# A change to a kernel

A Trainium2 kernel in raw Bass. Each change is traced through the code before it is run; then its result is given, and at the end why.

## The inputs

From the reference program:

~~~python
kernel_name = 'mk_prb_d2_jaxref_r8_4517a7'
~~~

The reference program's inputs, by name, type and shape:

~~~text
L0_attn_h: float32 [16, 256, 128]
L0_attn_Wqvk: float32 [128, 384]
L0_attn_Wo: float32 [128, 128]
L0_ffn_router_w: float32 [8, 128]
L0_ffn_router_b: float32 [8]
L0_ffn_W: float32 [8, 128, 256]
L0_ffn_V: float32 [8, 128, 256]
L0_ffn_W_out: float32 [8, 256, 128]
L1_attn_Wq: float32 [8, 16, 16]
L1_attn_Wk: float32 [8, 16, 16]
L1_attn_Wv: float32 [8, 16, 16]
L1_attn_W1: float32 [128, 128]
L1_attn_W2: float32 [128, 128]
L1_attn_gn_w: float32 [128]
L1_attn_gn_b: float32 [128]
L1_ffn_Wr: float32 [128, 8]
L1_ffn_br: float32 [8]
L1_ffn_W1: float32 [8, 128, 512]
L1_ffn_b1: float32 [8, 512]
L1_ffn_W2: float32 [8, 512, 128]
L1_ffn_b2: float32 [8, 128]
~~~

## The kernel

This version passes the check below. Parts that the changes do not touch are left out, as marked.

~~~python
from contextlib import ExitStack
import concourse.bass as bass
from concourse import mybir
F32 = mybir.dt.float32
F32R = mybir.dt.float32r
BF16 = mybir.dt.bfloat16
U32 = mybir.dt.uint32
ALU = mybir.AluOpType
ACT = mybir.ActivationFunctionType
AX = mybir.AxisListType
ds = bass.ds
P = 128
B, S, D = 16, 256, 128
N = B * S
NT = N // P
TB = S // P
EPS = 1e-5
H0, HD0 = 16, 8
# ... lines 19 to 26 left out
CLEARS = 8
# ... lines 28 to 31 left out
GH = 4
G0 = B * H0 // GH
G1 = B * H1 // GH
MIDDLE = 39
GPB0 = H0 // GH
RING = 8
# ... lines 38 to 41 left out
FIND = 21
# ... lines 43 to 50 left out
SLOT_ROWS = 64
# ... lines 52 to 61 left out
def build(nc, a, out):
    ctx = ExitStack()
    with ctx:
        def sb(name, shape, dt=F32, where=ctx):
            return where.enter_context(nc.sbuf_tensor(name, shape, dt))
# ... lines 67 to 72 left out
        ident = sb("ident", [P, P])
# ... lines 74 to 79 left out
        before = sb("before", [P, P], BF16)
# ... lines 81 to 98 left out
        era = ExitStack()
        w1_raw = sb("w1_raw", [P, 2 * P + PROJ1], where=era)
        y_top = sb("y_top", [P, NT, D], where=era)
        v_all = sb("v_all", [P, NT, H0 + 1, HD0], where=era)
# ... lines 103 to 123 left out
        which = sb("which", [P, 2, ST], where=era)
# ... lines 125 to 132 left out
        y_sb = y_more[:, 0:ST, :]
        act_s = sb("act_s", [P, 2, FH0], where=era)
        act_t = sb("act_t", [P, 2, FH0], where=era)
        act_g = sb("act_g", [P, 2, 2, FH0], where=era)
# ... lines 137 to 143 stand in the diff
        k_st = sb("k_st", [P, PAIRS, GH, S], BF16, where=era)
        qk_p = sb("qk_p", [P, 4, PARTS0, S], BF16, where=era)
        qk_rest = sb("qk_rest", [P, 2, 2, S], where=era)
        with ExitStack() as part:
# ... lines 148 to 150 left out
        with ExitStack() as part:
            stats1 = sb("stats1", [P, NT, 6], where=part)
            o_ring = sb("o_ring", [P, 2, S], where=part)
            probs = sb("probs", [P, HELD, 3, 512], where=part)
# ... lines 155 to 158 left out
        era = ExitStack()
# ... lines 160 to 178 left out
                xn1_ring = sb("xn1_ring", [P, 2, TB, D], where=sub)
# ... lines 180 to 197 left out
        ps = ctx.enter_context(nc.psum_tensor("ps", [P, 8, 512], F32))
        x_in = [sem(f"x_in{c}") for c in range(len(ARRIVE) - 1)]
        w_in, late_in, experts_in = sem("w_in"), sem("late_in"), sem("experts_in")
        zeroed = sem("zeroed")
# ... lines 202 to 206 left out
        rstd_ready = sem("rstd_ready")
        xn_ready = sem("xn_ready")
        xn_second = sem("xn_second")
# ... lines 210 to 218 left out
        early_done, early_max, late_done, late_max = (sem(n) for n in ("early_done", "early_max", "late_done", "late_max"))
        early_left, st_right = sem("early_left"), sem("st_right")
        mtr_done, mneg_done = sem("mtr_done"), sem("mneg_done")
        mrow_in = [sem(f"mrow_in{r}") for r in range(4)]
        early_cut, late_cut = sem("early_cut"), sem("late_cut")
        st_done, exp_done, pv_done, o_evac = sem("st_done"), sem("exp_done"), sem("pv_done"), sem("o_evac")
        o_turned, wv_put, wv_mm = sem("o_turned"), sem("wv_put"), sem("wv_mm")
        inverted = sem("inverted")
        v_here = sem("v_here")
        rden_done = sem("rden_done")
        wvn_done, wo_mm, at_put, x_attn, x1_done = (sem(n) for n in ("wvn_done", "wo_mm", "at_put", "x_attn", "x1_done"))
# ... lines 230 to 257 left out
        def num(g): return g[0] * RING + g[1]
        def div(g, by): return g[0] * (RING // by) + g[1] // by
        def plus(g, k): return g[0], g[1] + k
        def at(g, size): return g[1] % size
        def known(g): return isinstance(g[0], int)
        def run_groups(slot, middle=None, tail=0):
            for n in range(G0 + tail):
# ... lines 265 to 268 left out
            for s in range(B + 1 + TAIL1):
                step(s)
        def pair_added(b):
# ... lines 272 to 279 stand in the diff
            return (g[1] - after) // 2 % 2
        def past(g, n):
            return not known(g) or num(g) >= n
        def due(g, after):
            if (g[1] - after) % 2 or not past(g, after) or known(g) and num(g) - after >= 2 * B:
                return None
            return div(plus(g, -after), 2)
        def within(g, total):
            return not known(g) or num(g) < total
# ... lines 289 to 319 left out
        EARLY, LATE = slice(0, NT * 3 // 4), slice(NT * 3 // 4, NT)
        TAIL0 = 6
        LAST = G0 + TAIL0 - 1
# ... lines 323 to 327 left out
        def ps_qk(u): return ps[:, 4 * u + 1, :]
        def ps_v(u): return ps[:, 4 * u + 3, 0:TB * (D + E)].rearrange("p (t c) -> p t c", t=TB)
        def ps_s(c): return ps[:, c, :]
# ... lines 331 to 337 stand in the diff
        ps_slots = ps[0:SLOT_ROWS, 7, S:S + 2 * SLOT_TILES]
        def ps_count(n): return ps[:, 7, n * S:(n + 1) * S]
        by_expert = [P, NT, E]
# ... lines 341 to 344 left out
        def _(sp):
# ... lines 346 to 373 left out
            sp.wait_ge(zeroed, 2)
            for u in range(2):
                sp.dma_start(k_st[u * HALF + R0:u * HALF + R0 + 1, :, :, :].rearrange("o r n t -> o (r n t)").rearrange("o (n t) -> o n t", t=P),
                             ones_h[0:PAIRS * GH * S // P, :]).then_inc(ones_row, 16)
            expert_weights = ((w_up, "w_up"), (w_dn, "w_dn"))
            def load_expert(which, e):
                w, name = expert_weights[which]
                sp.dma_start(w[:, ds(e, 1), :, :], a[name][:, ds(e, 1), :, :]).then_inc(experts_in, 16)
# ... lines 382 to 389 left out
            def move_max(g):
                r = at(g, RING)
                sp.wait_ge(mneg_done, num(g) + 1)
# ... lines 393 to 398 left out
            def clear(c):
                rows = y_tok.rearrange("(p r) d -> p (r d)", p=P).rearrange("p (c n k) -> p c n k", c=CLEARS, k=512)
                sp.dma_start(rows[:, c], zero[:, :].unsqueeze(1).broadcast_to([P, 2 * N * D // P // CLEARS // 512, 512])).then_inc(cleared, 16)
            def bring_experts(k, brought):
                sp.wait_ge(y_out, SLOTS // P * 16)
                for c, y in enumerate((y_top, y_more)):
                    sp.dma_start(y[:, ds(k * (NT // 8), NT // 8), :],
                                 y_tok[ds(k * (N // 8) + c * N, N // 8)].rearrange("(t p) d -> p t d", p=P)).then_inc(brought, 16)
            def slot(g):
# ... lines 408 to 417 left out
                if num(g) == 2 * E + 1:
                    sp.wait_ge(zeroed, 6)
# ... lines 420 to 426 left out
                if g[1] % 2 == 1 and within(plus(g, 7), G0):
                    far = plus(g, 7)
                    sp.wait_ge(st_done, num(g) + 1)
                    if at(far, GPB0) == 0:
                        wait_stored(div(far, GPB0))
# ... lines 432 to 436 left out
            def load_raw(name, e, u):
                sp.dma_start(w_raw[:, u, :], a[name][:, ds(e, 1), :].rearrange("p o f -> p (o f)")).then_inc(raw_in[u], 16)
            def load_first(e):
                sp.dma_start(w1_first[:, :], a["w1_first"][:, ds(e, 1), :].rearrange("p o f -> p (o f)")).then_inc(first_in, 16)
# ... lines 441 to 458 left out
            def load_gate(j, e):
                sp.dma_start(gate_b[:, e, :], gate_rows[e:e + 1, ds(j * BLK, BLK)].broadcast_to([P, BLK])).then_inc(gate_in[e], 16)
            def store(j):
                sp.wait_ge(x2_done, j + 1)
                sp.dma_start(out[ds(j * BLK, BLK)].rearrange("(t p) d -> p t d", p=P), x[:, ds(j * TPB, TPB), :]).then_inc(out_done, 16)
# ... lines 464 to 483 left out
        def _(pool):
# ... lines 485 to 487 left out
                pool.sem_inc(qk_stored[v], 16)
            nc.gpsimd.memset(eps[:, :], EPS).then_inc(zeroed, 1)
            nc.gpsimd.memset(ones_h[:, :], 1.0).then_inc(zeroed, 1)
# ... lines 491 to 498 stand in the diff
            def middle_parts(b, v):
                pool.wait_ge(qk_res, b + 1 + CREDIT)
                if not isinstance(b, int) or b >= 1:
# ... lines 502 to 504 left out
            def add_router_bias():
                pool.wait_ge(late_in, LATE_IN * 16)
                pool.wait_ge(v_put, B + CREDIT)
                nc.gpsimd.tensor_tensor(logits0[:, :, :], v_all[:, :, H0, :], rb0[:, :].unsqueeze(1).broadcast_to(by_expert), ALU.add).then_inc(route_p, 1)
            add_router_bias()
# ... lines 510 to 517 stand in the diff
            def weigh_best(c):
                pool.wait_ge(route_d, c + 1)
                nc.gpsimd.tensor_tensor(r_a[:, 1, :, :], r_a[:, 0, :, :], rank_e[:, :].unsqueeze(1).broadcast_to(by_expert), ALU.mult)\
                    .then_inc(route_p, 1)
# ... lines 522 to 529 left out
            def place_choices():
                pool.wait_ge(route_p, 5)
                both = [P, 2, NT, E]
                nc.gpsimd.tensor_tensor(r_a[:, :, :, :], picked[:, :, :, :], rank[:, :, :].unsqueeze(1).broadcast_to(both), ALU.mult).then_inc(route_p, 1)
# ... lines 534 to 539 left out
            def add_experts(b):
                pool.wait_ge(gathered[b // 2 % 2], b // 4 * 32 + 32)
                if b <= 12:
                    pool.wait_ge(x_attn, b + 1)
# ... lines 544 to 559 left out
            def slot(g):
# ... lines 561 to 574 left out
                if g[1] % GPB0 == 2 and past(g, GPB0 + 2) and within(plus(g, GPB0 - 2), G0):
                    pool.wait_ge(pv_done, num(g) - 2)
# ... lines 577 to 607 left out
            def step(b):
# ... lines 609 to 612 left out
                if b >= 1:
                    pool.wait_ge(z_a, b)
                    tiles = z[:, (b - 1) % 2, :, :]
                    nc.gpsimd.tensor_tensor(tiles, tiles, gn_w[:, :].unsqueeze(1).broadcast_to([P, TB, D]), ALU.mult).then_inc(z_b, 1)
# ... lines 617 to 629 left out
            for b in range(B + 1):
# ... lines 631 to 633 left out
                for k in ((0,), (1,), (2, 3), (4,), (5, 6), (7,))[b - 8] if 8 <= b < 14 else ():
                    pool.wait_ge(gates_done, k + 1)
                    tiles = slice(k * (NT // PARTS), (k + 1) * (NT // PARTS))
                    nc.gpsimd.tensor_tensor(order[:, tiles, :, :], order[:, tiles, :, :],
                                            p1[:, tiles, :].unsqueeze(2).broadcast_to([P, NT // PARTS, E, E]), ALU.mult).then_inc(gates_done, 1)
# ... lines 639 to 658 left out
        def _(act):
# ... lines 660 to 671 left out
            def parts0(b, v):
# ... lines 673 to 677 left out
                nc.scalar.activation(qk_p[:, v, 1:7:5, :], ps_qk(u).rearrange("p (c t) -> p c t", c=2), ACT.Copy).then_inc(qk_hi, 1)
                act.wait_ge(v_mm, b + 1 + CREDIT)
                nc.scalar.activation(v_all[:, ds(b * TB, TB), :, :].rearrange("p t h d -> p t (h d)"),
                                     ps_v(u), ACT.Copy).then_inc(v_put, 1)
                if more(b, 3):
                    normalise0(b + 3, (v + 3) % 4)
            act.wait_ge(zeroed, 1)
# ... lines 685 to 692 left out
            nc.scalar.activation(warm[:, :], eps[:, :], ACT.Exp)
            def negate_max(g):
                act.wait_ge(mtr_done, num(g) + 1)
# ... lines 696 to 725 stand in the diff
                    if past(g, 3):
                        act.wait_ge(pv_done, num(g) - 2)
                    nc.scalar.activation(probs[:, at(g, HELD), :, :], ps[:, 3:6, :], ACT.Exp, scale=float(D) ** -0.5)\
                      .then_inc(exp_done, 1)
                if 0 <= num(g) - MARK < 4:
                    mark_tokens(num(g) - MARK)
                if num(g) == G0:
                    deviation1(1, EARLY)
                if num(g) == G0 + 1:
                    act.wait_ge(rstd_ready, B + 2)
                    normalise(0, 0)
                if num(g) == G0 + 2:
                    normalise(1, 1)
                if num(g) == G0 + 3:
                    high_x(0, 0)
                if num(g) == LAST:
# ... lines 742 to 746 left out
            def middle():
                for c in range(SLOTS // 512):
                    act.wait_ge(xgt_mm, c + 1)
                    nc.scalar.activation(xgT[:, c * 512:(c + 1) * 512], ps[:, c, :], ACT.Copy).then_inc(xgt_put, 1)
# ... lines 751 to 769 left out
            def normalise(b, u):
                if not isinstance(b, int) or b >= 7:
                    act.wait_ge(rstd_ready, B + 4)
                for t in range(TB):
                    n = b * TB + t
                    nc.scalar.activation(xn1_ring[:, u, t, :], x[:, ds(n, 1), :].rearrange("p o c -> p (o c)"), ACT.Identity,
                                         bias=shift[:, ds(n, 1)], scale=rstd[:, ds(n, 1)]).then_inc(xn_second, 1)
            def high_x(b, v):
                act.wait_ge(tr_done, B + b + 1)
                nc.scalar.activation(r32(x_hl[:, 0, ds(b * S, S)]), ps_t1(v % 2), ACT.Copy).then_inc(xh_put, 1)
            run_groups(slot, middle, TAIL0)
            def parts(b, v):
                u = v % 2
                act.wait_ge(p1_mm, b + 1 + CREDIT)
                nc.scalar.activation(sg[:, ds(b * TB, TB), :], p1_both(u)[:, :, D + E:PROJ1], ACT.Silu).then_inc(sg_put, 1)
# ... lines 785 to 803 left out
            def halve(b):
# ... lines 805 to 807 left out
                nc.scalar.activation(q_odd[:, b % 2, :], qk1[:, b, 0, :], ACT.Copy, scale=odd_rows[:, 0:1]).then_inc(halved, 1)
            def evacuate1(b):
# ... lines 810 to 812 left out
                nc.scalar.activation(o1[:, :], ps_o1, ACT.Copy).then_inc(o1_evac, 1)
# ... lines 814 to 835 left out
            def step(s):
                if s < B:
                    act.wait_ge(s1_done, s + 1)
                    for i in (2 * s, 2 * s + 1):
                        if i >= 3:
                            act.wait_ge(pv1_done, i - 2)
                        nc.scalar.activation(sc[:, i % 3, :, 2 * P:3 * P].rearrange("p (c x) t -> p c x t", x=2), rectangle(i % 2), ACT.Copy).then_inc(copied, 1)
# ... lines 843 to 848 left out
                if s == B + 2:
                    act.wait_ge(gt_mm, 1)
                    nc.scalar.activation(gT[:, :], ps_o1, ACT.Copy).then_inc(gt_put, 1)
# ... lines 852 to 859 left out
                if s % 2 == 1 and s < B:
                    e = s // 2
                    act.wait_ge(centred, e + 1)
                    nc.scalar.activation(r32(w1_h[:, e, :]), w_raw[:, e % 2, :], ACT.Copy).then_inc(w1_hi, 1)
# ... lines 864 to 873 left out
        def _(dve):
            def moments_of(b, v):
                for t in range(TB):
                    nc.vector.bn_stats(stats[:, v, t, :], x[:, ds(b * TB + t, 1), :].rearrange("p o c -> p (o c)")).then_inc(stats_done, 1)
# ... lines 878 to 884 left out
            def scale_of(b, v):
# ... lines 886 to 889 left out
                nc.vector.reciprocal(rstd[:, some], std[:, some]).then_inc(rstd_ready, 1)
# ... lines 891 to 937 left out
            def mark_best(c):
# ... lines 939 to 942 left out
                nc.vector.tensor_tensor(r_a[:, 0, :, :], here, best[c].unsqueeze(2).broadcast_to(by_expert), ALU.is_equal).then_inc(route_d, 1)
# ... lines 944 to 958 left out
            def count_ahead():
# ... lines 960 to 962 left out
                nc.vector.tensor_tensor_scan(flat[1], carry[:, :, :].rearrange("p e t -> p (e t)"), flat[0], 0.0, ALU.mult, ALU.add).then_inc(route_d, 1)
# ... lines 964 to 973 left out
            def mark_tiles(n):
                some = slice(n * NT // 2, (n + 1) * NT // 2)
                shape = [P, NT // 2, SLOT_TILES]
                nc.vector.tensor_tensor(in_tile[:, some, :], tile_of.rearrange("p c t -> p (c t)")[:, some].unsqueeze(2).broadcast_to(shape),
                                        places[:, CAP // SLOT_ROWS:CAP // SLOT_ROWS + SLOT_TILES].unsqueeze(1).broadcast_to(shape), ALU.is_equal).then_inc(tiles_marked, 1)
            def mark_rows(n):
                some = slice(n * 2 * NT // MARKS, (n + 1) * 2 * NT // MARKS)
                shape = [P, 2 * NT // MARKS, SLOT_ROWS]
                nc.vector.tensor_tensor(of_row[:, some, :], row.rearrange("p c t -> p (c t)")[:, some].unsqueeze(2).broadcast_to(shape),
                                        places[:, 0:SLOT_ROWS].unsqueeze(1).broadcast_to(shape), ALU.is_equal).then_inc(rows_marked, 1)
            def take_slots():
                dve.wait_ge(slots_mm, 1)
                for half in range(2):
                    rows = slice(half * SLOT_ROWS, (half + 1) * SLOT_ROWS)
                    nc.vector.tensor_copy(found[rows, :, :], ps_slots.rearrange("p (u c k) -> p u c k", u=2, k=2)[:, :, :, half]).then_inc(slots_put, 1)
# ... lines 989 to 999 left out
            def take_weights():
                dve.wait_ge(expert_rows, ST * 16)
                nc.vector.tensor_tensor(p_both[:, 0, :], xg[:, :, D], which[:, 0, :], ALU.mult).then_inc(weighted, 1)
                nc.vector.tensor_tensor(p_both[:, 1, :], xg[:, :, D + 1], which[:, 1, :], ALU.mult).then_inc(weighted, 1)
                dve.wait_ge(weighted, 2)
                nc.vector.tensor_tensor(p_slot[:, :], p_both[:, 0, :], p_both[:, 1, :], ALU.add).then_inc(weighted, 1)
            def weigh_experts():
# ... lines 1007 to 1009 left out
                nc.vector.tensor_tensor(pick_p[:, 1, :], r_s[:, 1, 0, :], pick_p[:, 0, :], ALU.mult).then_inc(weights_here, 1)
# ... lines 1011 to 1022 left out
            def row_max_early(g):
                dve.wait_ge(early_done, num(g) + 1)
                first = 3 if ahead_of_all(g) else 0
                nc.vector.tensor_reduce(m8[:, at(g, 2), :, 0], ps[:, first, :].rearrange("p (h k) -> p h k", h=GH), AX.X, ALU.max).then_inc(early_max, 1)
# ... lines 1027 to 1041 left out
            def stats_of(b):
                dve.wait_ge(x1_half, (b + 1) * 2)
                dve.wait_ge(x_attn, b + 1)
                for t in range(b * TB, (b + 1) * TB):
                    nc.vector.bn_stats(stats1[:, t, :], x[:, t, :]).then_inc(x1_done, 1)
            def slot(g):
                n = num(g)
                ahead_of_it = within(plus(g, 2), G0) and n != MIDDLE
                if ahead_of_it:
                    row_max_late(plus(g, 2))
                if n == COUNT:
# ... lines 1053 to 1060 stand in the diff
                    if attention_added(b) == n:
                        add_attention(b)
                if n == FIND + 1:
                    index_out()
# ... lines 1065 to 1087 left out
                if n == G0 + 4:
# ... lines 1089 to 1092 left out
            def shift_of(n, tiles):
                dve.wait_ge(std_ready, B // 2 + n)
                nc.vector.reciprocal(rstd[:, tiles], std[:, tiles]).then_inc(rstd_ready, 1)
                dve.wait_ge(rstd_ready, B + 2 * n - 1)
                nc.vector.scalar_tensor_tensor(out=shift[:, tiles], in0=moments[:, tiles, 0], scalar=-1.0, in1=rstd[:, tiles],
                                               op0=ALU.mult, op1=ALU.mult).then_inc(rstd_ready, 1)
# ... lines 1099 to 1117 stand in the diff
                nc.vector.tensor_tensor(tiles, tiles, ps_at0.rearrange("p (t c) -> p t c", t=TB), ALU.add).then_inc(x_attn, 1)
            def middle():
                row_max((0, MIDDLE + 2))
                take_weights()
                for e in range(E):
# ... lines 1123 to 1125 left out
                    nc.vector.tensor_tensor(act_t[:, :, :].rearrange("p c t -> p (c t)"), ps[:, 2 + e % 2, :],
                                            act_s[:, :, :].rearrange("p c t -> p (c t)"), ALU.mult).then_inc(gate_s, 1)
# ... lines 1128 to 1130 left out
                    nc.vector.tensor_tensor(act_g[:, e % 2, :, :].rearrange("p c t -> p (c t)"), ps[:, e % 2, :],
                                            act_t[:, :, :].rearrange("p c t -> p (c t)"), ALU.mult).then_inc(gated, 1)
# ... lines 1133 to 1140 left out
            def parts(b, v):
                u = v % 2
                dve.wait_ge(qk1_mm, b + 1)
                nc.vector.tensor_tensor(qk1[:, ds(b, 1), :, :].rearrange("p o c t -> p (o c) t"), ps_qk1(u).rearrange("p (c t) -> p c t", c=2),
                                        gam[:, :, :], ALU.mult).then_inc(qk1_put, 1)
                dve.wait_ge(sg_put, b + 1)
                nc.vector.tensor_copy(v1[:, ds(b * TB, TB), :], p1_both(u)[:, :, 0:D + E]).then_inc(lg1_put, 1)
# ... lines 1148 to 1154 left out
            def normalise_heads(b):
# ... lines 1156 to 1160 left out
                nc.vector.reciprocal(rs1[:, b % 2, :, :], sd1[:, b % 2, :, :]).then_inc(rden_done, 1)
                dve.wait_ge(rden_done, b + 1)
                nc.vector.tensor_tensor(z[:, b % 2, :, :].rearrange("p t (h d) -> p t h d", h=H1),
                                        ret[:, b % 2, :, :].rearrange("p t (h d) -> p t h d", h=H1),
                                        rs1[:, b % 2, :, :].unsqueeze(3).broadcast_to([P, TB, H1, HD1]), ALU.mult).then_inc(z_a, 1)
            def add_retention(b):
                dve.wait_ge(wo_mm, B + b + 1)
                tiles = x[:, b * TB:(b + 1) * TB, :]
                nc.vector.tensor_tensor(tiles, tiles, ps_at1.rearrange("p (t c) -> p t c", t=TB), ALU.add).then_inc(x_attn, 1)
# ... lines 1170 to 1174 left out
            def heads_step(s):
                if s < B:
                    dve.wait_ge(s1_done, s + 1)
                    for i in (2 * s, 2 * s + 1):
                        if i >= 3:
                            dve.wait_ge(pv1_done, i - 2)
                        nc.vector.tensor_tensor(sc[:, i % 3, :, 0:2 * P].rearrange("p h (j t) -> p h j t", t=P), diagonal(i % 2),
                                                upto[:, :].unsqueeze(1).unsqueeze(1).broadcast_to([P, GH, 2, P]), ALU.mult).then_inc(masked, 1)
# ... lines 1183 to 1240 left out
            def keep_experts():
# ... lines 1242 to 1244 left out
                nc.vector.tensor_tensor(gates[:, :, :], up_to, p1[:, :, :], ALU.mult).then_inc(gates_done, 1)
            run_steps(heads_step)
            def gate_expert(j, e):
# ... lines 1248 to 1256 left out
                nc.vector.scalar_tensor_tensor(out=acc[:, :] if e == 0 else yt[:, e % 2, :], in0=ps[:, 4 + e % 2, :], scalar=b2[:, e:e + 1],
                                               in1=gate_b[:, e, :], op0=ALU.add, op1=ALU.mult).then_inc(yv, 1)
# ... lines 1259 to 1262 left out
            dve.wait_ge(x_attn, 2 * B)
# ... lines 1264 to 1282 left out
        def _(pe):
# ... lines 1284 to 1309 left out
            def keep_on(bank, n):
                for _ in range(n):
                    nc.tensor.matmul(ps[:, bank, :].rearrange("p (h k) -> p h k", h=GH), ident_h[:, :],
                                     mask_qk[:, :].unsqueeze(1).broadcast_to([P, GH, P]), start=True, stop=True, skip_group_check=True)
            def stacks(g, u, n, rows):
                r = at(g, RING)
                return (st[u * HALF:u * HALF + rows, r // 2, r % 2 * 2 + n, :] for st in (q_st, k_st))
            def before_it(g): return 1 if num(g) == 2 else num(g)
# ... lines 1318 to 1324 stand in the diff
                if past(g, 2):
                    pe.wait_ge(late_max, before_it(g))
                for c in (1, 2):
                    nc.tensor.matmul(scores_at(g)(c).rearrange("p (h k) -> p h k", h=2)[:, :, P:S], ident_h[:, :],
                                     mask_qk[:, :].unsqueeze(1).broadcast_to([P, 2, P]), start=True, stop=False, skip_group_check=True)
            def early(g, u, n):
                qs, ks = stacks(g, u, n, R0)
                h = 2 * u + n
                return nc.tensor.matmul(scores_at(g)(0)[:, h * P:(h + 1) * P], qs[:, 0:P], ks[:, 0:P], start=False, stop=True, skip_group_check=True)
# ... lines 1334 to 1336 left out
            def turned_first(g, u, n):
                qs, ks = stacks(g, u, n, R0 + 1)
                return nc.tensor.matmul(ps_st(1 + u)[:, n * S:(n + 1) * S], ks[:, 0:P], qs[:, :], start=True, stop=True, skip_group_check=True)
# ... lines 1340 to 1343 left out
            def scores_alone(g):
                if at(g, RING) % 2 == 0:
                    pe.wait_ge(stack_in[at(g, RING) // 2], div(g, RING) * 64 + 64)
# ... lines 1347 to 1359 left out
            def scores(g):
                far = plus(g, 3)
                both = within(far, G0)
                if both:
                    if at(far, RING) % 2 == 0:
                        pe.wait_ge(stack_in[at(far, RING) // 2], div(far, RING) * 64 + 64)
                    for n in range(2):
                        for u in range(2):
                            last = late(far, u, n)
                    last.then_inc(late_done, 1)
                if past(g, 1):
                    pe.wait_ge(exp_done, num(g))
                else:
# ... lines 1373 to 1378 stand in the diff
                    right = turned_second(g, 1, n)
# ... lines 1380 to 1388 stand in the diff
                for n in range(2):
                    if both:
                        right = early(far, 1, n)
                    left = turned_second(g, 0, n)
                if both:
                    right.then_inc(early_done, 1)
                left.then_inc(st_done, 1)
            def turn_max(g):
                pe.wait_ge(late_max, num(g) + 1)
                pe.wait_ge(early_max, num(g) + 1)
                if past(g, 1):
                    pe.wait_ge(mneg_done, num(g))
                nc.tensor.transpose(ps_m, m8[:, at(g, 2), :, :].rearrange("p h t -> p (h t)"), ident[:, :]).then_inc(mtr_done, 1)
            def weigh(g):
                k, u, n = at(g, GPB0), at(g, RING) // GPB0, num(g) + 2
# ... lines 1404 to 1423 stand in the diff
                for n, lhs in enumerate((before, ones_h)):
                    last = nc.tensor.matmul(ps_count(n), lhs[:, :], chosen[:, :, :].rearrange("p t e -> p (t e)"), start=True, stop=True)
                last.then_inc(counted, 1)
            for n in range(3):
# ... lines 1428 to 1437 stand in the diff
                if n == COUNT:
# ... lines 1439 to 1444 stand in the diff
                    keep_on(7, 2)
                if n == FIND + 1:
                    pe.wait_ge(slots_put, 2)
# ... lines 1448 to 1473 stand in the diff
                    transposes(1, 1)
                if n == LAST:
                    pe.wait_ge(consts_ready, 6)
                    pe.wait_ge(exp_done, G0)
            def transposes(b, u):
                pe.wait_ge(xn_second, (b + 1) * TB)
                pe.wait_ge(xl_put, b + 1)
                for t in range(TB):
                    last = nc.tensor.transpose(ps_t1(u)[:, t * P:(t + 1) * P], xn1_ring[:, u, t, :], ident[:, :])
# ... lines 1483 to 1487 left out
            def products(b, v):
# ... lines 1489 to 1496 left out
                if b == 1:
                    pe.wait_ge(x_attn, B)
# ... lines 1499 to 1501 left out
            def find_slots():
                pe.wait_ge(rows_marked, MARKS)
                pe.wait_ge(tiles_known, 8)
                for n in range(2 * NT):
# ... lines 1506 to 1526 stand in the diff
                for t in range(TB):
                    last = nc.tensor.matmul(ps_at0[:, t * P:(t + 1) * P], wvn[:, b % 2, t * P:(t + 1) * P], w_o[:, :], start=True, stop=True)
                last.then_inc(wo_mm, 1)
            def middle():
# ... lines 1531 to 1534 left out
                pe.wait_ge(early_max, n + 3)
# ... lines 1536 to 1571 left out
            def scores1(s):
# ... lines 1573 to 1577 left out
                def product(k, h):
                    odd, key, query = ((0, 1, 1), (0, 0, 0), (1, 1, 1), (1, 0, 0), (0, 0, 1), (1, 0, 1))[k]
                    rows = slice(32 * h, 32 * h + (2 * HD1 if odd else HD1))
# ... lines 1581 to 1592 left out
            def weigh1(s, k):
                pe.wait_ge(masked, 2 * s + 1 + k)
                pe.wait_ge(copied, 2 * s + 1 + k)
                if k == 0:
# ... lines 1597 to 1599 left out
                    if s >= 4:
                        pe.wait_ge(x_attn, B + s - 3)
# ... lines 1602 to 1623 left out
            def project1(b):
                pe.wait_ge(zt_put, b + 1)
                pe.wait_ge(o1_evac, min(b + 4, B))
                if b >= 1:
                    pe.wait_ge(x_attn, B + b)
# ... lines 1629 to 1634 left out
            def hidden(j, m):
# ... lines 1636 to 1646 left out
                three(ps[:, m % 4, :], [w[:, e, c * P:(c + 1) * P] for w in (w1_h, w1_l)],
                      [x_hl[:, i, ds(j * BLK, BLK)] for i in range(2)]).then_inc(h_mm, 1)
            def step(s):
# ... lines 1650 to 1660 left out
                if s == B + 2:
                    pe.wait_ge(gates_done, PARTS + 2)
                    pe.wait_ge(x_attn, 2 * B - 2)
# ... lines 1664 to 1709 left out
def kernel(**inputs):
# ... lines 1711 to 1719 left out
    return r.results[0]["out_0"].reshape(B, S, D)
def prepare(inputs, np):
    i = {k: np.ascontiguousarray(v) for k, v in inputs.items()}
    at = np.arange(P)
    tables = np.zeros((P, 2, P), np.float32)
    tables[:, 0, :] = np.where(at[None, :] > at[:, None], np.float32(NEG), np.float32(0))
    tables[:, 1, :] = (at[:, None] < at[None, :])
    ex = np.arange(E)
    gamma = (1.0 - np.exp(np.linspace(np.log(1.0 / 512.0), np.log(1.0 / 32.0), H1))).astype(np.float32).astype(np.float64)
    place = np.arange(S)
    gam = np.stack([np.repeat(gamma[:, None] ** k, HD1, axis=0) for k in (place[None, :], -place[None, :])], axis=1)
# ... lines 1731 to 1737 stand in the diff
            m[h, :, h, :] = w[h]
        return m.reshape(P, P)
    qvk = i["L0_attn_Wqvk"]
    return {
        "h": np.ascontiguousarray(i["L0_attn_h"].reshape(NT, P, D).transpose(1, 0, 2)),
        "ident": np.eye(P, dtype=np.float32),
        "tables": tables,
        "upto": (at[:, None] <= at[None, :]).astype(np.float32),
        "w_q": by_depth(qvk[:, 0:D]),
        "w_k": by_depth(qvk[:, 2 * D:3 * D]),
        "w_vr": np.concatenate([qvk[:, D:2 * D], i["L0_ffn_router_w"].T], axis=1),
# ... lines 1749 to 1767 left out
~~~

## The check

Each version is built for the chip and then run in the instruction-level simulator with its race detector on. The run must end, and the outputs must be finite and agree with the reference within bounds. A version can fail by a data race, a semaphore race, a deadlock, NaN or inf, wrong values, a read of memory that it has not written, or a refusal by the build. The simulator fills memory that was never written with NaN and refuses most reads of bytes that still belong to an earlier tile.

## Change 1, to the kernel above

~~~diff
--- before.py
+++ after.py
@@ -137,7 +137,7 @@
         wv_tok = sb("wv_tok", [P, 2, TB, D], where=era)
         wvn = sb("wvn", [P, 2, S], where=era)
         rden = sb("rden", [P, 2, TB, 2 * GH], where=era)
-        v_ring = sb("v_ring", [P, 2, TB, H0, 2 * HD0], where=era)
+        v_ring = sb("v_ring", [P, 2, TB, H0 // 2, 6 * HD0], where=era)
         m8 = sb("m8", [P, 2, GH, TB], where=era)
         m_neg = sb("m_neg", [2 * GH, 4, P], BF16, where=era)
         q_st = sb("q_st", [P, PAIRS, GH, S], BF16, where=era)
@@ -272,8 +272,8 @@
             return BRING + 2 + 6 * b // 5
         def pair_counted(b):
             return BRING + 4 + 6 * b // 5 if b <= 12 else 4 * b + 10 - (b == B - 1)
-        def heads_turned(b, t):
-            return 4 * b + 8 + (t if b < B - 2 else 0)
+        def heads_turned(b):
+            return 4 * b + 8
         def attention_added(b):
             return 4 * b + 10 if b < B - 1 else LAST
         def half_ring(g, after):
@@ -331,7 +331,7 @@
         def ps_st(c): return ps[:, 3 + c, :]
         def ahead_of_all(g): return known(g) and num(g) == 1
         ps_o = ps[:, 6, 0:S]
-        ps_m = ps[0:2 * GH, 6, S:S + P]
+        ps_m = ps[0:2 * GH, 0, 0:P]
         def ps_heads(t): return ps[:, 6, 2 * S - (t + 1) * P:2 * S - t * P]
         ps_tok = ps[:, 7, 0:S]
         ps_at0 = ps[:, 7, S:2 * S]
@@ -491,8 +491,10 @@
             nc.gpsimd.memset(carry[:, :, 1:NT], 1.0).then_inc(zeroed, 1)
             nc.gpsimd.memset(carry[:, :, 0:1], 0.0).then_inc(zeroed, 1)
             nc.gpsimd.memset(zero[:, :], 0.0).then_inc(zeroed, 1)
-            nc.gpsimd.memset(v_ring[:, :, :, :, :], 1.0).then_inc(zeroed, 1)
+            nc.gpsimd.memset(v_ring[:, :, :, :, :], 0.0).then_inc(zeroed, 1)
             pool.wait_ge(zeroed, 6)
+            nc.gpsimd.memset(v_ring.rearrange("p u t i c -> p (u t i) c")[:, :, HD0:5 * HD0 + 1:4 * HD0], 1.0).then_inc(zeroed, 1)
+            pool.wait_ge(zeroed, 7)
             def low0(b, v):
                 pool.wait_ge(qk_mid, b + 1)
                 nc.gpsimd.tensor_tensor(qk_p[:, v, 3:5, :], qk_rest[:, v % 2, :, :], qk_p[:, v, 2:6:3, :], ALU.subtract).then_inc(qk_lo, 1)
@@ -510,8 +512,8 @@
             low0(B - 1, 3)
             def put_values(b, u):
                 for t in range(TB):
-                    last = nc.gpsimd.tensor_copy(v_ring[:, u, t, :, 0:HD0],
-                                                 v_all[:, ds(b * TB + t, 1), 0:H0, :].rearrange("p o h d -> p (o h) d"))
+                    last = nc.gpsimd.tensor_copy(v_ring[:, u, t, :, :].rearrange("p i (k d) -> p i k d", d=HD0)[:, :, 0:5:4, :],
+                                                 v_all[:, ds(b * TB + t, 1), 0:H0, :].rearrange("p o (i k) d -> p (o i) k d", k=2))
                 last.then_inc(v_here, 1)
             for u in range(2):
                 put_values(u, u)
@@ -696,30 +698,30 @@
                 if past(g, 4):
                     act.wait_ge(mrow_in[at(g, 4)], div(g, 4) * 16)
                 nc.scalar.activation(m_neg[:, at(g, 4), :], ps_m, ACT.Copy, scale=-1.0).then_inc(mneg_done, 1)
-            def evacuate(g):
-                act.wait_ge(pv_done, num(g) + 1)
-                if past(g, 2):
-                    act.wait_ge(o_turned, num(g) - 1)
-                nc.scalar.activation(o_ring[:, at(g, 2), :], ps_o, ACT.Copy).then_inc(o_evac, 1)
+            def evacuate_pair(i):
+                act.wait_ge(pv_done, 2 * i + 2)
+                if i >= 2:
+                    act.wait_ge(o_turned, i - 1)
+                nc.scalar.activation(o_ring[:, i % 2, :], ps_o, ACT.Copy).then_inc(o_evac, 1)
             def mark_tokens(n):
                 act.wait_ge(tiles_marked, n + 1)
                 some = slice(n * NT // 2, (n + 1) * NT // 2)
                 nc.scalar.activation(of_tile[:, some, 0, :], in_tile[:, some, :], ACT.Copy, scale=places[:, P + 2 * NT:P + 2 * NT + 1]).then_inc(tiles_known, 1)
             def put_heads0(b, t):
-                act.wait_ge(wv_mm, 2 * b + t + 1 if b < B - 2 else 2 * b + 2)
+                act.wait_ge(wv_mm, 2 * b + 2)
                 if b >= 2:
                     act.wait_ge(wo_mm, b - 1)
-                nc.scalar.activation(wvn[:, b % 2, t * P:(t + 1) * P], ps_heads(t if b >= B - 2 else 0), ACT.Copy).then_inc(wvn_done, 1)
+                nc.scalar.activation(wvn[:, b % 2, t * P:(t + 1) * P], ps_heads(t), ACT.Copy).then_inc(wvn_done, 1)
             for n in range(2):
                 negate_max((0, n))
             def slot(g):
                 if within(plus(g, 2), G0):
                     negate_max(plus(g, 2))
-                if past(g, 3) and within(plus(g, -3), G0):
-                    evacuate(plus(g, -3))
+                if num(g) % 2 == 0 and 4 <= num(g) <= G0 + 2:
+                    evacuate_pair(num(g) // 2 - 2)
                 for b in range(B):
-                    for t in range(TB):
-                        if heads_turned(b, t) == num(g):
+                    if heads_turned(b) == num(g):
+                        for t in range(TB):
                             put_heads0(b, t)
                 if within(g, G0):
                     act.wait_ge(st_done, num(g) + 1)
@@ -1053,8 +1055,8 @@
                     take_counts()
                 if ahead_of_it:
                     row_max_early(plus(g, 2))
-                if n >= 5 and n % 2 == 1 and within(plus(g, -5), G0):
-                    divide_pair(plus(g, -5))
+                if n % 2 == 1 and 5 <= n <= G0 + 3:
+                    divide_pair((n - 5) // 2)
                 if n == FIND:
                     take_slots()
                 for b in range(B):
@@ -1099,19 +1101,18 @@
             def low_x(b, v):
                 dve.wait_ge(xh_put, b + 1)
                 nc.vector.tensor_tensor(r32(x_hl[:, 1, ds(b * S, S)]), ps_t1(v % 2), x_hl[:, 0, ds(b * S, S)], ALU.subtract).then_inc(xl_put, 1)
-            def divide_pair(g):
-                k, u, n = at(g, GPB0), at(g, RING) // GPB0, num(g) // 2
-                dve.wait_ge(o_turned, num(g) + 2)
-                if k == 0 and past(g, 8):
-                    dve.wait_ge(wv_mm, 2 * div(g, GPB0) - 2)
+            def divide_pair(i):
+                b, half = divmod(i, 2)
+                dve.wait_ge(o_turned, i + 1)
+                if half == 0 and b >= 2:
+                    dve.wait_ge(wv_mm, 2 * b - 2)
                 heads = ps_tok.rearrange("p (t h r) -> p t h r", t=TB, h=2 * GH)
-                nc.vector.reciprocal(rden[:, n % 2, :, :], heads[:, :, :, HD0]).then_inc(inverted, 1)
-                dve.wait_ge(inverted, n + 1)
-                nc.vector.tensor_tensor(wv_tok[:, u, :, k * GH * HD0:(k + 2) * GH * HD0].rearrange("p t (h d) -> p t h d", h=2 * GH),
-                                        heads[:, :, :, 0:HD0], rden[:, n % 2, :, :].unsqueeze(3).broadcast_to([P, TB, 2 * GH, HD0]), ALU.mult).then_inc(wv_put, 1)
+                nc.vector.reciprocal(rden[:, i % 2, :, :], heads[:, :, :, HD0]).then_inc(inverted, 1)
+                dve.wait_ge(inverted, i + 1)
+                nc.vector.tensor_tensor(wv_tok[:, b % 2, :, half * D // 2:(half + 1) * D // 2].rearrange("p t (h d) -> p t h d", h=2 * GH),
+                                        heads[:, :, :, 0:HD0], rden[:, i % 2, :, :].unsqueeze(3).broadcast_to([P, TB, 2 * GH, HD0]), ALU.mult).then_inc(wv_put, 1)
             def add_attention(b):
                 dve.wait_ge(wo_mm, b + 1)
-                dve.wait_ge(o_turned, min(4 * b + 7, G0))
                 if b > 12:
                     dve.wait_ge(x1_half, (b + 1) * 2)
                 tiles = x[:, ds(b * TB, TB), :]
@@ -1318,7 +1319,7 @@
             def scores_at(g): return ps_st if ahead_of_all(g) else ps_s
             def mask_early(g):
                 if past(g, 2):
-                    pe.wait_ge(early_max, before_it(g))
+                    pe.wait_ge(mneg_done, num(g))
                 nc.tensor.matmul(scores_at(g)(0).rearrange("p (h k) -> p h k", h=GH), ident_h[:, :],
                                  mask_qk[:, :].unsqueeze(1).broadcast_to([P, GH, P]), start=True, stop=False, skip_group_check=True)
             def mask_late(g):
@@ -1373,6 +1374,10 @@
                     pe.wait_ge(late_max, 2)
                     pe.wait_ge(early_max, 2)
                 pe.wait_ge(mrow_in[at(g, 4)], div(g, 4) * 16 + 16)
+                for u in range(2):
+                    turned_first(g, u, 0)
+                if both:
+                    mask_early(far)
                 for n in range(2):
                     if both:
                         left = early(far, 0, n)
@@ -1380,9 +1385,8 @@
                 if both:
                     left.then_inc(early_left, 1)
                 right.then_inc(st_right, 1)
-                for n in range(2):
-                    for u in range(2):
-                        turned_first(g, u, n)
+                for u in range(2):
+                    turned_first(g, u, 1)
                 if both:
                     pe.wait_ge(early_left, num(far) + 1)
                 pe.wait_ge(st_right, num(g) + 1)
@@ -1404,20 +1408,20 @@
                 pe.wait_ge(early_cut, num(g) + 1)
                 if k == 0:
                     pe.wait_ge(v_here, div(g, GPB0) + 1)
-                if past(g, 1):
-                    pe.wait_ge(o_evac, num(g))
-                pe.wait_ge(mneg_done, min(n + 3, G0))
-                if n >= 8 and n % GPB0 < TB:
-                    pe.wait_ge(wvn_done, (n - 8) // GPB0 * TB + (n % GPB0 + 1 if n < G0 else TB))
+                if num(g) % 2 == 0 and num(g) >= 2:
+                    pe.wait_ge(o_evac, num(g) // 2)
+                if n >= 8 and n % GPB0 == 0:
+                    pe.wait_ge(wvn_done, (n - 8) // GPB0 * TB + TB)
+                rows = slice(k % 2 * 2 * HD0, k % 2 * 2 * HD0 + 4 * HD0)
                 for h in range(GH):
-                    nc.tensor.matmul(ps_o[32 * h:32 * h + 2 * HD0, :], v_ring[:, u, 0, k * GH + h, :],
+                    nc.tensor.matmul(ps_o[32 * h:32 * h + 4 * HD0, :], v_ring[:, u, 0, k // 2 * GH + h, rows],
                                      probs[:, at(g, HELD), 1 + h // 2, h % 2 * S:(h % 2 + 1) * S],
-                                     start=True, stop=False, skip_group_check=True)
+                                     start=(k % 2 == 0), stop=False, skip_group_check=True)
                 pe.wait_ge(late_cut, num(g) + 1)
                 for h in range(GH):
-                    last = nc.tensor.matmul(ps_o[32 * h:32 * h + 2 * HD0, P:S], v_ring[:, u, 1, k * GH + h, :],
+                    last = nc.tensor.matmul(ps_o[32 * h:32 * h + 4 * HD0, P:S], v_ring[:, u, 1, k // 2 * GH + h, rows],
                                             probs[:, at(g, HELD), 0, h * P:(h + 1) * P],
-                                            start=False, stop=True, skip_group_check=True)
+                                            start=False, stop=(k % 2 == 1), skip_group_check=True)
                 last.then_inc(pv_done, 1)
             def count():
                 pe.wait_ge(counted, 1)
@@ -1428,10 +1432,13 @@
                 if n == 1:
                     pe.wait_ge(qk_res, B + CREDIT)
                     pe.wait_ge(v_put, B + CREDIT)
+                if n == 2:
+                    turn_max((0, 1))
+                    keep_on(7, 2)
                 scores_alone((0, n))
-                if n:
+                if n == 1:
                     keep_on(7, 2)
-                    turn_max((0, n - 1))
+                    turn_max((0, 0))
                     keep_on(7, 2)
             def slot(g):
                 n, k = num(g), g[1] % GPB0
@@ -1439,6 +1446,11 @@
                     count()
                 if n < 2:
                     keep_on(7, 3)
+                if n == FIND:
+                    pe.wait_ge(wv_put, (FIND - 5) // 2)
+                    find_slots()
+                if n % 2 == 1 and 5 <= n <= G0 + 3:
+                    turn_out((n - 5) // 2)
                 if within(plus(g, 3), G0):
                     mask_late(plus(g, 3))
                 if n < 2:
@@ -1448,26 +1460,18 @@
                 for b in range(B):
                     if attention_added(b) == n:
                         attention_out(b)
-                    for t in range(TB):
-                        if heads_turned(b, t) == n:
-                            turn_heads(b, t)
+                    if heads_turned(b) == n:
+                        turn_heads(b)
                 if n == COUNT:
                     pe.wait_ge(counted, 3)
-                if n == FIND:
-                    pe.wait_ge(wv_put, (FIND - 4) // 2)
-                    find_slots()
-                if past(g, 4) and within(plus(g, -4), G0):
-                    turn_out(plus(g, -4))
                 if within(plus(g, 2), G0):
                     turn_max(plus(g, 2))
-                if within(plus(g, 3), G0):
-                    mask_early(plus(g, 3))
                 if within(g, G0):
                     scores(g)
                 if past(g, 2) and within(plus(g, -2), G0):
                     weigh(plus(g, -2))
                 if n == G0 + 1:
-                    pe.wait_ge(early_max, G0)
+                    pe.wait_ge(mneg_done, G0)
                     transposes(0, 0)
                 if n == G0 + 3:
                     pe.wait_ge(late_max, G0)
@@ -1506,21 +1510,21 @@
                     last = nc.tensor.matmul(ps_slots, of_row[:, n, :], of_tile[:, n, :, :].rearrange("p u c -> p (u c)"),
                                             start=(n == 0), stop=(n == 2 * NT - 1), skip_group_check=True)
                 last.then_inc(slots_mm, 1)
-            def turn_out(g):
-                pe.wait_ge(o_evac, num(g) + 1)
-                if g[1] % 2 == 0 and past(g, 2):
-                    pe.wait_ge(wv_put, num(g) // 2)
-                if g[1] % GPB0 == 3 and past(g, 7):
-                    pe.wait_ge(x_attn, div(plus(g, -7), GPB0) + 1)
+            def turn_out(i):
+                pe.wait_ge(o_evac, i + 1)
+                if i >= 1:
+                    pe.wait_ge(wv_put, i)
+                if i % 2 == 1 and i >= 3:
+                    pe.wait_ge(x_attn, (i - 3) // 2 + 1)
                 for t in range(TB):
-                    last = nc.tensor.matmul(ps_tok.rearrange("p (t k c) -> p t k c", t=TB, k=2)[:, t, g[1] % 2, :], o_ring[:, at(g, 2), t * P:(t + 1) * P],
-                                            ident[:, :].rearrange("p (h k r) -> p h k r", k=2, r=2 * HD0)[:, :, 0, :], start=True, stop=True)
+                    last = nc.tensor.transpose(ps_tok[:, t * P:(t + 1) * P], o_ring[:, i % 2, t * P:(t + 1) * P], ident[:, :])
                 last.then_inc(o_turned, 1)
-            def turn_heads(b, t):
+            def turn_heads(b):
                 pe.wait_ge(wv_put, (b + 1) * GPB0 // 2)
-                if heads_turned(b, t) >= G0 - 2:
-                    pe.wait_ge(o_evac, min(heads_turned(b, t) - 2, G0))
-                nc.tensor.transpose(ps_heads(t if b >= B - 2 else 0), wv_tok[:, b % 2, t, :], ident[:, :]).then_inc(wv_mm, 1)
+                if heads_turned(b) >= G0 - 2:
+                    pe.wait_ge(o_evac, min(heads_turned(b) // 2 - 1, G0 // 2))
+                for t in range(TB):
+                    nc.tensor.transpose(ps_heads(t), wv_tok[:, b % 2, t, :], ident[:, :]).then_inc(wv_mm, 1)
             def attention_out(b):
                 pe.wait_ge(wvn_done, TB * (b + 1))
                 pe.wait_ge(wv_put, min(2 * b + 3, G0 // 2))
@@ -1731,7 +1735,7 @@
     def rows(v):
         return np.ascontiguousarray(np.broadcast_to(v, (P,) + v.shape))
     def by_depth(w):
-        return np.ascontiguousarray(w.reshape(P, 2, 2, 2, 2, HD0).transpose(0, 5, 1, 3, 2, 4).reshape(P, P))
+        return np.ascontiguousarray(w.reshape(P, 2, 2, 2, 2, HD0).transpose(0, 5, 1, 2, 4, 3).reshape(P, P))
     def diagonal(w):
         m = np.zeros((H1, HD1, H1, HD1), np.float32)
         for h in range(H1):
~~~

### Trace

1. Hunks in order.
 - `v_ring`: [P,2,TB,16,16] becomes [P,2,TB,8,48], 4096 to 6144 bytes per partition.
 - `heads_turned(b)` is always 4b+8.
 - `ps_m` moves from bank 6 to bank 0.
 - Pool: `v_ring` is zeroed, a strided ones memset is added, `zeroed` reaches 7, and `put_values` is reindexed.
 - ACT: `evacuate_pair(i)`, `put_heads0`, slot order.
 - DVE: `divide_pair(i)`; `add_attention` loses its `o_turned` wait.
 - PE: `mask_early` wait and place, `turned_first` split, `weigh` accumulates pairs in bank 6, prelude order, `turn_out` and `find_slots` moved up, `turn_heads` does both tiles.
 - `by_depth` permutation.

2. Values in `v_ring`. `HD0:5*HD0+1:4*HD0` is 8:41:32, so columns 8 and 40 are ones. `put_values` writes k=0 and 4 of six 8-wide blocks: columns 0-7 (head 2i) and 32-39 (head 2i+1). For even k the lhs columns are 0-31: value, one at 8, zeros. For odd k they are 16-47: sixteen zeros, value at 16-23, one at 24. The two groups fill rows 0-15 and 16-31 of a 32-row quadrant. Nothing later writes the zero columns. `pool.wait_ge(zeroed, 7)` precedes the copies, and `v_here` carries that order to PE. The SP wait for 6 still covers the first six memsets, `zero` among them.

3. Do the heads agree? Group k, lane h uses head 2*(k//2*4+h)+k%2. With head bits (a,b,c,d) that gives k=(a,d), h=(b,c). The old column order was (hd, k-high, h-high, k-low, h-low); the new transpose (0,5,1,2,4,3) gives (hd,a,b,d,c), the same pattern. After `turn_out`, token column 32h+16*parity+r is h'=2h+parity, head 8*half+h', which is where `divide_pair` puts it. The denominator is at r=8. The numbers agree.

4. Does the pair sum survive in bank 6? The Trainium skill's PSUM page says a start clears written-bits over the whole bank for the quadrants written. An even group starts; the odd one has `start=(k % 2 == 0)` false and must find the bits set. `ps_m` no longer shares the bank. `turn_heads(b)` does: it comes in slot 4b+8, before `weigh(4b+6)`, which is even, and after `weigh(4b+5)`, which closed its pair. b=0: slot 8 lies between groups 5 and 6. b=14: slot 64, between 61 and 62. b=15: slot 68, after all groups. No pair is open. Group starts in quadrant h do not touch the others.

5. Can `middle` clear bank 6? DVE's `row_max((0, MIDDLE + 2))` and the skipped slot 39 place it before slot 39, with pair (36,37) open. Its printed banks are 0-3 and the `xgT` banks; the down-projection lines are left out. In the old code bank 6 also held group 36's unevacuated output there, which suggests, but does not prove, that the bank is avoided.

6. Is the evacuation of bank 6 ordered? `evacuate_pair(i)` waits `pv_done` 2i+2, and `weigh(2i+2)` waits `o_evac` i+1. In slot 8 `turn_heads(0)` has no `o_evac` wait, yet pair 2 is evacuated in that slot. ACT first runs `negate_max(10)`, which needs `turn_max(10)`, issued after `turn_heads`; matmuls complete in order, so the read follows. From slot 62 on there is no `negate_max`; `heads_turned(b) >= G0 - 2` adds the wait: slot 64 waits 31, slot 68 waits 32. `weigh(4b+6)` waits `wvn_done` 2b+2, closing the head reads.

7. `ps_m` in bank 0. `turn_max(g)` waits `early_max` g+1, so DVE is done with the bank. `mask_early(far)` waits `mneg_done` num(far), so ACT has read every earlier maximum. In the prelude `turn_max((0,1))` comes before `scores_alone((0,2))`, whose mask waits 2: satisfiable. Group 1 scores in banks 3-5, so bank 0 is free. In slot n ACT negates n+2 first, so PE's wait of n+3 in `scores(n)` is met. `transposes(0,0)` now waits `mneg_done` G0. The mask still starts just ahead of `early`, with no transpose into bank 0 between.

8. `turned_first(g,u,0)` moved ahead of the loop: does it outrun anything? The `exp_done` and `mrow_in` waits precede it, and its banks 4 and 5 remain one row tile each. The `early_left` and `st_right` crossing waits stay.

9. Bank 7. `turn_out(i)` in slot 2i+5 waits `o_evac` i+1 (ACT slot 2i+4) and `wv_put` i (DVE slot 2i+3). For odd i it waits `x_attn` (i-3)//2+1: i=3 waits 1, i=31 waits 15 from slot 66. `attention_out(b)` in slot 4b+10 waits `wv_put` 2b+3, matching the last `turn_out`, i=2b+2. So the removed `o_turned` wait has cover: the next write waits for `x_attn`. At FIND=21, `find_slots` waits `wv_put` 8 (pairs through i=7, slot 19), then `turn_out(8)` follows. DVE divides pair 8 before `take_slots`, and `o_turned` 9 orders that read after the transposes. Slot 22 waits `slots_put` 2 before `attention_out(3)`.

10. `count()` in bank 7: would `turn_out` slip between it and `pe.wait_ge(counted, 3)`? Only if COUNT is odd and at least 5. COUNT is left out. The printed `count` has no `wv_put` wait, which fits a COUNT before the first `turn_out`. It stays open.

11. Ring reuse. `o_ring[i%2]` waits `o_turned` i-1; `wv_tok` half 0 waits `wv_mm` 2b-2, heads through b-2. Last pair: i=31 evacuates in slot 66, turns out and divides in 67, turns heads in 68, adds attention at 69. No wait circles back.

12. Legality: outputs at partitions 0, 32, 64, 96 with 32 rows; Pool stays in SBUF; the copy has three free dimensions. The 2 KiB growth and its effect on the later era's addresses depend on left-out lines.

13. Nothing printed fails. The riskiest access is the odd group's accumulation without a start in bank 6, closed by the even slot 4b+8 and by `pe.wait_ge(wvn_done, (n - 8) // GPB0 * TB + TB)`. The unseen COUNT, middle banks and era addresses leave some doubt, mostly as a data race. The forecast is a pass.

Verdict before the run: it passes the check (chance of passing: 73 in 100).

### Result

The version failed with a data race.

~~~text
RaceCondition: Single-core race (core 0)
WRITE(xn1_ring) without proper synchronization with prior op READ(probs) which is PE instruction #2156, but this WRITE is only synchronized with PE instructions through #2152.
Prior Instruction I-8389 :  PE Matmult out=[dt.float32@ps_set+396288:[[4096, 32], [1, 256]]] in=[dt.float32@probs_set+4352:[[4608, 128], [1, 256]], dt.float32@v_ring_set+1104:[[1536, 128], [1, 32]]] start_tensor_calc=True stop_tensor_calc=False tile_size=(128, 32) tile_position=(0, 96) 
Current Instruction I-2299 : ACT Activation wait:S[rstd_ready]>=18 out=[dt.float32@xn1_ring_set:[[512, 128], [1, 128]]] in=[dt.float32@x_set:[[4096, 128], [1, 128]], dt.float32@shift_set:[[32, 128], [1, 1]], dt.float32@rstd_set:[[32, 128], [1, 1]], 0] func=ActivationFunctionType.Identity  update:S[xn_second]++1
~~~

## Trying a fix

The current instruction is ACT's first `normalise(0, 0)` write, slot `G0 + 1` = 65, after `rstd_ready` 18. The prior one is PE: `probs` offset 4352 = 2*1536 + 1280 gives ring place 2 and h = 3; `v_ring` offset 1104 = 768 + 336 gives u = 1, k = 2. That is `weigh` of group 62. Formerly ACT called `evacuate` for 62 first in slot 65, waiting `pv_done` 63. `evacuate_pair` runs only in even slots: slot 64 waits 62, slot 66 waits 64. That replacement lost the order; the 2 KiB larger `v_ring` likely moved `probs` under `xn1_ring`. `#2152` is likely the second transpose of `turn_heads(14)`. The repair tried here restores 63 before `normalise(0, 0)`; shrinking `v_ring` would undo the zero padding. `normalise(1, 1)` already follows the wait for 64.

~~~diff
--- before.py
+++ after.py
@@ -735,4 +735,5 @@
                     deviation1(1, EARLY)
                 if num(g) == G0 + 1:
+                    act.wait_ge(pv_done, G0 - 1)
                     act.wait_ge(rstd_ready, B + 2)
                     normalise(0, 0)
~~~

The last late product of group 62 raises `pv_done` to 63, so the wait covers its early read too. PE reaches it in slot 64 on `o_evac` 31 and `wvn_done` 30, both supplied by ACT in slot 64, so no circle forms. Group 63 uses ring place 0, outside the reported overlap. The remaining risk is another later tensor moved onto live bytes by the larger `v_ring`, or a hidden clash around the unseen COUNT; a pass is likelier. Chance of passing: 77 in 100.

The patched version passed the check.

The pass confirms that a wait for `pv_done` 63 before `normalise(0, 0)` is enough in the simulator; the patched version was not run on a chip. The patch cures the race and undoes no part of the change. It gives up only an overlap of that call with group 62's last products, which the old kernel also lacked. That the larger `v_ring` moved the buffers stays a guess at left-out lines. The check reported no other fault in the patched version.

## Why change 1 failed

The rule, from the Trainium skill's overview page, is that engines run in parallel and unsynchronised access to the same memory is a real hazard. Reused bytes need an order from the last reader to the new writer. Before the change, the wait inside `evacuate` supplied it as a side effect, ahead of `normalise(0, 0)` in ACT's own queue; `rstd_ready` did not replace it. A chip could thus read overwritten probabilities; not run.

The trace in hindsight. Step 6 quoted "`evacuate_pair(i)` waits `pv_done` 2i+2" but tested it only for bank 6. It did not ask what else in ACT's queue had leaned on the removed per-group wait. Step 11 listed "i=31 evacuates in slot 66" without noticing that slot 65 was left with no `pv_done` wait. Step 12 set aside the later era's addresses, and no step visited `normalise(0, 0)`.

The printed code showed the loss of order: `probs` is allocated in `part`, whose block ends before the second `era = ExitStack()`, and `xn1_ring` is allocated after that in `sub`. Comparing the waits of slot 65 before and after the change raises the question; the exact overlap came with the message.

Step 10's open question about `count()` did not turn into a fault: the patched version keeps those lines and passes in the simulator. Step 13's "Nothing printed fails" was too strong, and the bank 6 accumulation that it called the riskiest access was not the fault.

To carry over. When per-group waits are merged into per-pair waits, compute the semaphore value each engine has reached at every later write into reused memory, including slots that now have no wait of their own.
